# A change to a kernel

A Trainium2 kernel in Tile for eight cores. Each change is traced through the code before it is run; then its result is given, and at the end why.

## The inputs

From the reference program:

~~~python
kernel_name = 'mk_seq_postln_d1_jaxref_r4_8d1ddb'
~~~

The reference program's inputs, by name, type and shape, before any split over the cores:

~~~text
L0_attn_x: bfloat16 [4, 1024, 512]
L0_attn_Wq: bfloat16 [512, 1024]
L0_attn_Wk: bfloat16 [512, 256]
L0_attn_Wv: bfloat16 [512, 256]
L0_attn_Wo: bfloat16 [1024, 512]
L0_attn_lambda_q1: bfloat16 [32]
L0_attn_lambda_k1: bfloat16 [32]
L0_attn_lambda_q2: bfloat16 [32]
L0_attn_lambda_k2: bfloat16 [32]
L0_attn_gn_w: bfloat16 [1024]
L0_attn_gn_b: bfloat16 [1024]
L0_ffn_W_up: bfloat16 [2048, 512]
L0_ffn_W_gate: bfloat16 [2048, 512]
L0_ffn_W_down: bfloat16 [512, 2048]
~~~

## The kernel

This version passes the check below.

~~~python
import math
import ml_dtypes
import numpy as np
import concourse.bass as bass
import concourse.tile as tile
from concourse import mybir
BF = mybir.dt.bfloat16
F32 = mybir.dt.float32
I32 = mybir.dt.int32
ACT = mybir.ActivationFunctionType
ALU = mybir.AluOpType
AX = mybir.AxisListType
ENG = mybir.EngineType
GROUP = [list(range(8))]
T = 1024
SCALE = 1.0 / math.sqrt(32.0)
RL_LO = 1e-30
RL_HI = 1e20
def input_shard_spec():
    j = ("core_b", "hbm")
    r = ("core_a", "core_b", "hbm")
    return {
        "L0_attn_Wq": (None, j),
        "L0_attn_Wk": (None, j),
        "L0_attn_Wv": (None, j),
        "L0_attn_gn_w": (j,),
        "L0_attn_gn_b": (j,),
        "L0_ffn_W_up": (r, None),
        "L0_ffn_W_gate": (r, None),
        "L0_ffn_W_down": (None, r),
    }
def _tables():
    d = np.arange(128) % 32
    inv = 1.0 / 10000.0 ** ((d // 2) * 2 / 32.0)
    ang = inv[:, None] * np.arange(T)[None, :]
    cossin = np.concatenate([np.cos(ang), np.sin(ang)], axis=1)
    rot = np.zeros((128, 128), np.float32)
    for p in range(0, 128, 2):
        rot[p + 1, p] = -1.0
        rot[p, p + 1] = 1.0
    ident = np.eye(128, dtype=np.float32)
    blk = np.kron(np.eye(2), np.ones((64, 64))).astype(np.float32) / 64.0
    bf = ml_dtypes.bfloat16
    return cossin.astype(bf), np.concatenate([rot, ident], axis=1).astype(bf), blk
def kernel(tc, ins, outs):
    nc = tc.nc
    x = ins["L0_attn_x"]
    out = outs[0]
    cossin_np, rotid_np, blk_np = _tables()
    cs_d = nc.inline_tensor(cossin_np, name="cs_tab")
    ri_d = nc.inline_tensor(rotid_np, name="ri_tab")
    bo_d = nc.inline_tensor(blk_np, name="bo_tab")
    with (
        tc.tile_pool(name="const", bufs=1) as cp,
        tc.tile_pool(name="big", bufs=5) as bp,
        tc.tile_pool(name="work", bufs=2) as wp,
        tc.tile_pool(name="psS", bufs=3, space=bass.MemoryType.PSUM) as psS,
        tc.tile_pool(name="psM", bufs=2, space=bass.MemoryType.PSUM) as psM,
        tc.manual_schedule(engines={ENG.PE, ENG.Activation, ENG.Pool, ENG.DVE}),
    ):
        pid = nc.sync.partition_id()
        xt = [bp.tile([128, 8, 512], BF, tag="big", name=f"x{b}") for b in range(2)]
        xsrc = [x[bass.ds((pid // 4) * 2 + b, 1), :, :].rearrange("o (n p) d -> p (o n) d", p=128) for b in range(2)]
        cs_src = cs_d[:, :].rearrange("p (c t) -> p c t", c=2)
        rotid = cp.tile([128, 256], BF, name="rotid")
        rot = rotid[:, 0:128]
        ident = rotid[:, 128:256]
        wk1 = cp.tile([128, 4, 64], BF, name="wk1")
        wq = cp.tile([128, 4, 256], BF, name="wq")
        wv = cp.tile([128, 4, 64], BF, name="wv")
        cs = cp.tile([128, 2, T], BF, name="cs")
        wnat = bp.tile([128, 4, 1024], BF, tag="big", name="wnat")
        wu_n = wnat[:, 0, :].rearrange("p (n d) -> p n d", n=2)
        wg_n = wnat[:, 1, :].rearrange("p (n d) -> p n d", n=2)
        wd_n = wnat[:, 2, :].rearrange("p (n d) -> p n d", n=4)
        lam4 = cp.tile([128, 4, 32], BF, name="lam4")
        gnwb = cp.tile([128, 2, 2], BF, name="gnwb")
        bones = cp.tile([128, 128], F32, name="bones")
        wo = cp.tile([128, 8, 512], BF, name="wo")
        xres = cp.tile([128, 4, 512], BF, name="xres")
        nc.scalar.dma_start(out=rotid[:], in_=ri_d[:, :])
        nc.scalar.dma_start(out=wk1[:], in_=ins["L0_attn_Wk"][:, :].rearrange("(k p) f -> p k f", p=128))
        nc.scalar.dma_start(out=wq[:], in_=ins["L0_attn_Wq"][:, :].rearrange("(k p) f -> p k f", p=128))
        def load_x(b, n0):
            for n in range(n0, n0 + 4, 2):
                nc.sync.dma_start(out=xt[b][:, n : n + 2, :], in_=xsrc[b][:, n : n + 2, :])
        load_x(0, 0)
        nc.sync.dma_start(out=cs[:, :, 0:512], in_=cs_src[:, :, 0:512])
        nc.sync.dma_start(out=wv[:], in_=ins["L0_attn_Wv"][:, :].rearrange("(k p) f -> p k f", p=128))
        load_x(0, 4)
        nc.sync.dma_start(out=cs[:, :, 512:T], in_=cs_src[:, :, 512:T])
        for n, k in enumerate(("q1", "k1", "q2", "k2")):
            nc.sync.dma_start(out=lam4[:, n, :], in_=ins["L0_attn_lambda_" + k][None, :].to_broadcast([128, 32]))
        nc.sync.dma_start(out=wu_n, in_=ins["L0_ffn_W_up"][:, :].rearrange("(n p) d -> p n d", p=128))
        nc.sync.dma_start(out=wg_n, in_=ins["L0_ffn_W_gate"][:, :].rearrange("(n p) d -> p n d", p=128))
        nc.sync.dma_start(out=wd_n, in_=ins["L0_ffn_W_down"][:, :].rearrange("(n p) e -> p n e", p=128))
        load_x(1, 0)
        load_x(1, 4)
        nc.sync.dma_start(out=gnwb[:, 0, :], in_=ins["L0_attn_gn_w"][:].rearrange("(b p) -> p b", p=128))
        nc.sync.dma_start(out=gnwb[:, 1, :], in_=ins["L0_attn_gn_b"][:].rearrange("(b p) -> p b", p=128))
        nc.sync.dma_start(out=bones[:], in_=bo_d[:, :])
        nc.sync.dma_start(out=wo[:], in_=ins["L0_attn_Wo"][:, :].rearrange("(k p) d -> p k d", p=128))
        nc.sync.dma_start(out=xres[:], in_=x[:, bass.ds(pid * 128, 128), :].rearrange("b p d -> p b d"))
        warm = cp.tile([128, 512], BF, name="warm")
        nc.vector.memset(warm[:], 0.0)
        neghalf = cp.tile([128, 2], F32, name="neghalf")
        nc.gpsimd.memset(neghalf[:], -0.5)
        onesf = cp.tile([128, 128], F32, name="onesf")
        nc.gpsimd.memset(onesf[:], 1.0 / (2048 * 512))
        one1 = cp.tile([128, 1], F32, name="one1")
        nc.gpsimd.memset(one1[:], 1.0)
        vaug = []
        for b in range(2):
            va = cp.tile([128, 8, 65], BF, name=f"va{b}")
            nc.gpsimd.memset(va[:, :, 64:65], 1.0)
            vaug.append(va)
        wk = cp.tile([128, 4, 2, 64], BF, name="wk")
        for c in range(2):
            nc.vector.tensor_copy(out=wk[:, :, c, :], in_=wk1[:])
        pwarm = psS.tile([128, 2, 512], F32, tag="S", name="pwarm")
        for n in range(10):
            nc.tensor.matmul(pwarm[:, n % 2, :], lhsT=warm[:, 0:128], rhs=warm[:], start=True, stop=True)
        qk = [cp.tile([128, 3, T], BF, name=f"qr{b}") for b in range(2)]
        class Project:
            def __init__(self, b):
                self.b = b
                self.xT = bp.tile([128, 4, T], BF, tag="big", name=f"xT{b}")
                self.state = {}
            def xpose(self, n, act=False):
                b = self.b
                pt = psM.tile([128, 4, 128], BF, tag="m", name=f"pt{b}_{n}")
                for k in range(4):
                    nc.tensor.transpose(pt[:, k, :], xt[b][:, n, k * 128 : (k + 1) * 128], ident)
                dst = self.xT[:, :, n * 128 : (n + 1) * 128]
                if act:
                    nc.scalar.copy(out=dst, in_=pt[:])
                else:
                    nc.vector.tensor_copy(out=dst, in_=pt[:])
            def proj(self, h, blk, dense=False):
                b = self.b
                if dense:
                    pp = psS.tile([128, 2, 512], F32, tag="S", name=f"pp{b}{h}{blk}")
                    dst, rdst = pp[:, 0, :], pp[:, 1, :]
                else:
                    pp = psM.tile([128, 512], F32, tag="m", name=f"pp{b}{h}{blk}")
                    dst, rdst = pp[:], None
                for k in range(4):
                    w = wk[:, k, :, :] if blk == 2 else wq[:, k, blk * 128 : (blk + 1) * 128]
                    nc.tensor.matmul(dst, lhsT=w, rhs=self.xT[:, k, h * 512 : (h + 1) * 512], start=(k == 0), stop=(k == 3))
                qs = wp.tile([128, 512], BF, tag="qs", bufs=3, name=f"qs{b}{h}{blk}")
                if dense:
                    nc.scalar.copy(out=qs[:], in_=dst)
                else:
                    nc.vector.tensor_copy(out=qs[:], in_=dst)
                t1 = wp.tile([128, 512], BF, tag="t1", name=f"t1{b}{h}{blk}")
                eng = nc.vector if b == 0 else nc.gpsimd
                eng.tensor_tensor(out=t1[:], in0=qs[:], in1=cs[:, 0, h * 512 : h * 512 + 512], op=ALU.mult)
                self.state[h, blk] = (qs, t1, rdst)
            def rope(self, h, blk):
                b, qr = self.b, qk[self.b]
                qs, t1, pr = self.state.pop((h, blk))
                if pr is None:
                    prt = psM.tile([128, 512], F32, tag="m", name=f"pr{b}{h}{blk}")
                    pr = prt[:]
                nc.tensor.matmul(pr, lhsT=rot, rhs=qs[:], start=True, stop=True)
                t2 = wp.tile([128, 512], BF, tag="t2", name=f"t2{b}{h}{blk}")
                nc.vector.tensor_tensor(out=t2[:], in0=pr, in1=cs[:, 1, h * 512 : h * 512 + 512], op=ALU.mult)
                nc.vector.tensor_tensor(out=qr[:, blk, h * 512 : (h + 1) * 512], in0=t1[:], in1=t2[:], op=ALU.add)
            def vproj(self, h):
                b = self.b
                pv = psM.tile([128, 4, 64], F32, tag="m", name=f"pv{b}{h}")
                for n in range(4):
                    for k in range(4):
                        nc.tensor.matmul(pv[:, n, :], lhsT=self.xT[:, k, (4 * h + n) * 128 : (4 * h + n + 1) * 128], rhs=wv[:, k, :], start=(n == 0 and k == 0), stop=(k == 3), skip_group_check=True)
                nc.vector.tensor_copy(out=vaug[b][:, 4 * h : 4 * h + 4, 0:64], in_=pv[:])
            def half_dense(self, h):
                for n in range(4):
                    self.xpose(4 * h + n, act=n % 2 == 1)
                self.proj(h, 2, True)
                self.proj(h, 0, True)
                self.rope(h, 2)
                self.proj(h, 1, True)
                self.rope(h, 0)
                self.vproj(h)
                self.rope(h, 1)
            def half_units(self, h):
                u = [lambda n=n: self.xpose(4 * h + n) for n in range(4)]
                u.append(lambda: self.proj(h, 2))
                u.append(lambda: self.vproj(h))
                u.append(lambda: self.rope(h, 2))
                u.append(lambda: self.proj(h, 0))
                u.append(lambda: self.rope(h, 0))
                u.append(lambda: self.proj(h, 1))
                u.append(lambda: self.rope(h, 1))
                return u
        W = {}
        W["part"] = cp.tile([128, 3], F32, name="wpart")
        def ternary_abs(n):
            nc.scalar.activation(out=wnat[:, 3, :], in_=wnat[:, n, :], func=ACT.Abs, accum_out=W["part"][:, n : n + 1])
        def ternary_gather():
            allp = cp.tile([128, 8, 3], F32, name="allp")
            with tc.collective(replica_groups=GROUP, shared_outs=[allp[:]], sems=1) as cc:
                (s0,) = cc.sems
                inc = cc.remote_dma_broadcast_einops(allp[:], W["part"][:], remote_sem=s0, repeat="R p f -> S p R f")
                cc.wait_inc(s0, inc, acquire=[allp[:]])
            W["allp"] = allp
        def ternary_scale():
            tot = cp.tile([128, 3], F32, name="wtot")
            nc.vector.tensor_reduce(out=tot[:], in_=W["allp"][:].rearrange("p r f -> p f r"), axis=AX.X, op=ALU.add)
            pw = psM.tile([128, 512], F32, tag="m", name="pw")
            nc.tensor.matmul(pw[:, 0:3], lhsT=onesf[:], rhs=tot[:], start=True, stop=True)
            sc = cp.tile([128, 3], F32, name="wsc")
            nc.vector.tensor_scalar(out=sc[:], in0=pw[:, 0:3], scalar1=1e-8, scalar2=None, op0=ALU.add)
            th = cp.tile([128, 2, 3], F32, name="wth")
            nc.vector.tensor_scalar(out=th[:, 0, :], in0=sc[:], scalar1=0.5, scalar2=None, op0=ALU.mult)
            nc.vector.tensor_scalar(out=th[:, 1, :], in0=sc[:], scalar1=-0.5, scalar2=None, op0=ALU.mult)
            ssum = cp.tile([128, 1], F32, name="ssum")
            nc.vector.tensor_tensor(out=ssum[:], in0=sc[:, 1:2], in1=sc[:, 2:3], op=ALU.mult)
            nc.vector.tensor_tensor(out=ssum[:], in0=ssum[:], in1=th[:, 0, 0:1], op=ALU.mult)
            W["th"], W["ssum"] = th, ssum
            W["wsend"] = bp.tile([128, 3072], BF, tag="big", name="wsend")
        def ternary_quant(n, half):
            sl = slice(half * 512, half * 512 + 512)
            w, c, th = wnat[:, n, sl], wnat[:, 3, sl], W["th"]
            nc.vector.tensor_scalar(out=c, in0=w, scalar1=th[:, 1, n : n + 1], scalar2=None, op0=ALU.is_lt)
            nc.vector.scalar_tensor_tensor(out=w, in0=w, scalar=th[:, 0, n : n + 1], in1=c, op0=ALU.is_gt, op1=ALU.subtract)
        def ternary_pose(n, half):
            tq = wnat[:, n, :]
            na, nb = (2, 4) if n < 2 else (4, 2)
            ws = W["wsend"][:, n * 1024 : (n + 1) * 1024].rearrange("p (k a c) -> p a k c", k=nb, a=na)
            ni = na // 2
            pt = psM.tile([128, ni, nb, 128], BF, tag="m", name=f"wtp{n}{half}")
            for i in range(ni):
                for k in range(nb):
                    s = ((half * ni + i) * nb + k) * 128
                    nc.tensor.transpose(pt[:, i, k, :], tq[:, s : s + 128], ident)
            nc.vector.tensor_copy(out=ws[:, half * ni : (half + 1) * ni, :, :], in_=pt[:])
        def ternary_send():
            wall = cp.tile([128, 8, 3072], BF, name="wall")
            with tc.collective(replica_groups=GROUP, shared_outs=[wall[:]], sems=1) as cc:
                (s0,) = cc.sems
                inc = cc.remote_dma_broadcast_einops(wall[:], W["wsend"][:], remote_sem=s0, repeat="R p f -> S p R f")
                cc.wait_inc(s0, inc, acquire=[wall[:]])
            W["wall"] = wall
        OTs = [bp.tile([128, 2, T], BF, tag="OT", bufs=2, name=f"OT{b}") for b in range(2)]
        bst = [cp.tile([128, 2, 2, 6], F32, name=f"bst{b}") for b in range(2)]
        rls = [cp.tile([128, 16, 4], F32, name=f"rl{b}") for b in range(2)]
        Os = {}
        seen = [set(), set()]
        steps = []
        for b in range(2):
            for i in (range(8), (4, 5, 6, 7, 3, 2, 1, 0))[b]:
                for blk in range(2):
                    for j0 in range(0, i + 1, 4):
                        steps.append((b, i, blk, j0, min(4, i + 1 - j0)))
        NS = len(steps)
        Stile, etile, accs = {}, {}, {}
        def scores(u):
            b, i, blk, j0, n = steps[u]
            qr = qk[b]
            S = [psS.tile([128, 2, 512], F32, tag="S", name=f"S{u}_{p}") for p in range(2)]
            for jj in range(n):
                j = j0 + jj
                for rg in range(4):
                    ps = slice(rg * 32, rg * 32 + 32)
                    nc.tensor.matmul(
                        S[rg // 2][:, rg % 2, jj * 128 : (jj + 1) * 128],
                        lhsT=qr[ps, 2, j * 128 : (j + 1) * 128],
                        rhs=qr[ps, blk, i * 128 : (i + 1) * 128],
                        start=True, stop=True, skip_group_check=True,
                    )
            Stile[u] = S
        def exps(u, p):
            b, i, blk, j0, n = steps[u]
            e = wp.tile([128, 2, 512], BF, tag="e", bufs=6, name=f"e{u}_{p}")
            nc.scalar.activation(out=e[:, :, 0 : n * 128], in_=Stile[u][p][:, :, 0 : n * 128], func=ACT.Exp, scale=SCALE)
            if j0 + n == i + 1:
                dg = e[:, :, (n - 1) * 128 : n * 128]
                nc.gpsimd.affine_select(out=dg, in_=dg, pattern=[[0, 2], [1, 128]], compare_op=ALU.is_ge, fill=0.0, base=0, channel_multiplier=-1)
            etile[u, p] = e
        def av(u, p):
            b, i, blk, j0, n = steps[u]
            if j0 == 0 and p == 0:
                accs[b, i, blk] = psM.tile([128, 4, 65], F32, tag="m", name=f"acc{b}{i}{blk}")
            acc = accs[b, i, blk]
            e = etile.pop((u, p))
            for jj in range(n):
                for m in range(2):
                    nc.tensor.matmul(
                        acc[:, 2 * p + m, :],
                        lhsT=e[:, m, jj * 128 : (jj + 1) * 128],
                        rhs=vaug[b][:, j0 + jj, :],
                        start=(j0 == 0 and jj == 0 and p == 0 and m == 0),
                        stop=(j0 + jj == i),
                        skip_group_check=True,
                    )
            if p == 1 and j0 + n == i + 1:
                finish_block(b, i, blk, acc)
        def finish_block(b, i, blk, acc):
            if blk == 0:
                Os[b, i] = wp.tile([128, 2, 128], BF, tag="O", bufs=3, name=f"O{b}{i}")
            O = Os[b, i]
            rl = rls[b][:, 2 * i + blk, :]
            nc.vector.reciprocal(out=rl, in_=acc[:, :, 64])
            nrm = wp.tile([128, 2, 2, 64], F32, tag="nrm", name=f"nrm{b}{i}{blk}")
            nc.vector.tensor_tensor(out=nrm[:].rearrange("p a m f -> p (a m) f"), in0=acc[:, :, 0:64], in1=rl[:, :, None].to_broadcast([128, 4, 64]), op=ALU.mult)
            nc.vector.scalar_tensor_tensor(
                out=O[:, blk, :].rearrange("p (a f) -> p a f", a=2),
                in0=nrm[:, :, 1, :], scalar=nlam[:, 0:1], in1=nrm[:, :, 0, :], op0=ALU.mult, op1=ALU.add,
            )
        def transpose_O(b, i):
            O, OT = Os.pop((b, i)), OTs[b]
            po = psM.tile([128, 2, 128], BF, tag="m", name=f"po{b}{i}")
            for blk in range(2):
                nc.tensor.transpose(po[:, blk, :], O[:, blk, :], ident)
            nc.vector.tensor_copy(out=OT[:, :, i * 128 : (i + 1) * 128], in_=po[:])
            seen[b].add(i)
            q = i // 4
            if all(4 * q + r in seen[b] for r in range(4)):
                for blk in range(2):
                    nc.vector.bn_stats(out=bst[b][:, blk, q, :], in_=OT[:, blk, q * 512 : (q + 1) * 512])
        def guard(b):
            ext = cp.tile([128, 2], F32, name=f"ext{b}")
            flat = rls[b][:].rearrange("p a m -> p (a m)")
            nc.vector.tensor_reduce(out=ext[:, 0:1], in_=flat, axis=AX.X, op=ALU.min)
            nc.vector.tensor_reduce(out=ext[:, 1:2], in_=flat, axis=AX.X, op=ALU.max)
            nc.vector.tensor_scalar(out=ext[:, 0:1], in0=ext[:, 0:1], scalar1=RL_LO, scalar2=None, op0=ALU.is_lt)
            bad = cp.tile([128, 1], F32, name=f"bad{b}")
            nc.vector.scalar_tensor_tensor(out=bad[:], in0=ext[:, 1:2], scalar=RL_HI, in1=ext[:, 0:1], op0=ALU.is_gt, op1=ALU.add)
            pb = psM.tile([1, 1], F32, tag="m", name=f"pb{b}")
            nc.tensor.matmul(pb[:], lhsT=bad[:], rhs=one1[:], start=True, stop=True)
            flag = cp.tile([1, 1], I32, name=f"flag{b}")
            nc.vector.tensor_copy(out=flag[:], in_=pb[:])
            rv = nc.values_load(flag[0:1, 0:1], skip_runtime_bounds_check_because="only compared with zero")
            with tc.If(rv > 0):
                exact_attention(b)
        def exact_attention(b):
            qr, va, OT = qk[b], vaug[b], OTs[b]
            qflat = qr[:].rearrange("p c t -> p (c t)")
            OTflat = OT[:].rearrange("p c t -> p (c t)")
            sx = bp.tile([128, T], F32, tag="big", name=f"xs{b}")
            xe = bp.tile([128, 2, T], BF, tag="big", name=f"xe{b}")
            msk = bp.tile([128, 2 * T], F32, tag="big", name=f"xk{b}")
            mx = wp.tile([128, 1], F32, tag="xm", bufs=1, name=f"xm{b}")
            rl = wp.tile([128, 4], F32, tag="xrl", bufs=1, name=f"xrl{b}")
            nrm = wp.tile([128, 2, 2, 64], F32, tag="xn", bufs=1, name=f"xn{b}")
            O = wp.tile([128, 128], BF, tag="xO", bufs=1, name=f"xO{b}")
            qsel = wp.tile([128, 128], BF, tag="xq", bufs=1, name=f"xq{b}")
            nc.gpsimd.memset(msk[:], 0.0)
            nc.gpsimd.affine_select(out=msk[:], in_=msk[:], pattern=[[-1, 2 * T]], compare_op=ALU.is_ge, fill=-3.0e38, base=T, channel_multiplier=1)
            with tc.For_i(0, 2) as blk:
                with tc.For_i(0, 8) as i:
                    acc = psM.tile([128, 4, 65], F32, tag="m", name=f"xacc{b}")
                    nc.vector.tensor_copy(out=qsel[:], in_=qflat[:, bass.ds(blk * T + i * 128, 128)])
                    for rg in range(4):
                        ps = slice(rg * 32, rg * 32 + 32)
                        for h in range(2):
                            Sx = psM.tile([128, 512], F32, tag="m", name=f"xS{b}{rg}{h}")
                            nc.tensor.matmul(Sx[:], lhsT=qsel[ps, :], rhs=qr[ps, 2, h * 512 : (h + 1) * 512], start=True, stop=True)
                            nc.vector.tensor_tensor(out=sx[:, h * 512 : (h + 1) * 512], in0=Sx[:], in1=msk[:, bass.ds(T - i * 128 + h * 512, 512)], op=ALU.add)
                        nc.vector.tensor_reduce(out=mx[:], in_=sx[:], axis=AX.X, op=ALU.max)
                        nc.vector.tensor_scalar(out=sx[:], in0=sx[:], scalar1=mx[:, 0:1], scalar2=None, op0=ALU.subtract)
                        nc.scalar.activation(out=xe[:, 0, :], in_=sx[:], func=ACT.Exp, scale=SCALE)
                        pt = psM.tile([128, 8, 128], BF, tag="m", name=f"xp{b}{rg}")
                        for j in range(8):
                            nc.tensor.transpose(pt[:, j, :], xe[:, 0, j * 128 : (j + 1) * 128], ident)
                        nc.vector.tensor_copy(out=xe[:, 1, :], in_=pt[:].rearrange("p a b -> p (a b)"))
                        for j in range(8):
                            nc.tensor.matmul(acc[:, rg, :], lhsT=xe[:, 1, j * 128 : (j + 1) * 128], rhs=va[:, j, :], start=(rg == 0 and j == 0), stop=(j == 7), skip_group_check=True)
                    nc.vector.reciprocal(out=rl[:], in_=acc[:, :, 64])
                    nc.vector.tensor_tensor(out=nrm[:].rearrange("p a m f -> p (a m) f"), in0=acc[:, :, 0:64], in1=rl[:, :, None].to_broadcast([128, 4, 64]), op=ALU.mult)
                    nc.vector.scalar_tensor_tensor(
                        out=O[:].rearrange("p (a f) -> p a f", a=2),
                        in0=nrm[:, :, 1, :], scalar=nlam[:, 0:1], in1=nrm[:, :, 0, :], op0=ALU.mult, op1=ALU.add,
                    )
                    po = psM.tile([128, 128], BF, tag="m", name=f"xpo{b}")
                    nc.tensor.transpose(po[:], O[:], ident)
                    nc.vector.tensor_copy(out=OTflat[:, bass.ds(blk * T + i * 128, 128)], in_=po[:])
            for q in range(2):
                for blk in range(2):
                    nc.vector.bn_stats(out=bst[b][:, blk, q, :], in_=OT[:, blk, q * 512 : (q + 1) * 512])
        def group_norm_send(b):
            OT = OTs[b]
            mv = cp.tile([128, 2, 2], F32, name=f"mv{b}")
            for blk in range(2):
                nc.vector.bn_aggr(out=mv[:, blk, :], in_=bst[b][:, blk, :, :].rearrange("p a b -> p (a b)"))
            sq = cp.tile([128, 2, 1], F32, name=f"sq{b}")
            nc.vector.tensor_tensor(out=sq[:], in0=mv[:, :, 0:1], in1=mv[:, :, 0:1], op=ALU.mult)
            nc.vector.tensor_tensor(out=mv[:, :, 1:2], in0=mv[:, :, 1:2], in1=sq[:], op=ALU.add)
            pg = psM.tile([128, 512], F32, tag="m", name=f"pg{b}")
            nc.tensor.matmul(pg[:, 0:4], lhsT=bones[:], rhs=mv[:].rearrange("p a b -> p (a b)"), start=True, stop=True)
            gs = cp.tile([128, 2, 2], F32, name=f"gs{b}")
            nc.vector.tensor_copy(out=gs[:].rearrange("p a b -> p (a b)"), in_=pg[:, 0:4])
            gv = cp.tile([128, 2], F32, name=f"gv{b}")
            nc.vector.tensor_tensor(out=gv[:], in0=gs[:, :, 0], in1=gs[:, :, 0], op=ALU.mult)
            nc.vector.tensor_tensor(out=gv[:], in0=gs[:, :, 1], in1=gv[:], op=ALU.subtract)
            nc.vector.tensor_scalar(out=gv[:], in0=gv[:], scalar1=1e-5, scalar2=None, op0=ALU.add)
            nc.gpsimd.tensor_tensor(out=gv[:], in0=gv[:], in1=neghalf[:], op=ALU.pow)
            ga = cp.tile([128, 2], F32, name=f"ga{b}")
            nc.vector.tensor_tensor(out=ga[:], in0=gv[:], in1=gn08[:, 0, :], op=ALU.mult)
            gc = cp.tile([128, 2], F32, name=f"gc{b}")
            nc.vector.tensor_tensor(out=gc[:], in0=gs[:, :, 0], in1=ga[:], op=ALU.mult)
            nc.vector.tensor_tensor(out=gc[:], in0=gn08[:, 1, :], in1=gc[:], op=ALU.subtract)
            snd = bp.tile([128, 8, 256], BF, tag="snd", bufs=2, name=f"snd{b}")
            for blk in range(2):
                nc.vector.tensor_scalar(
                    out=snd[:, :, blk * 128 : (blk + 1) * 128],
                    in0=OT[:, blk, :].rearrange("p (r t) -> p r t", r=8),
                    scalar1=ga[:, blk : blk + 1], scalar2=gc[:, blk : blk + 1], op0=ALU.mult, op1=ALU.add,
                )
            rcv = cp.tile([128, 8, 256], BF, name=f"rcv{b}")
            col = tc.collective(replica_groups=GROUP, shared_outs=[rcv[:]], sems=1)
            cc = col.__enter__()
            (s0,) = cc.sems
            inc = cc.remote_dma_broadcast_einops(rcv[:], snd[:], remote_sem=s0, rearrange="R p S f -> S p R f")
            rcvs[b] = rcv
            def arrive():
                cc.wait_inc(s0, inc, acquire=[rcv[:]])
                col.__exit__(None, None, None)
            return arrive
        rcvs = {}
        def layernorm(u, o, nm):
            st = wp.tile([128, 6], F32, tag="lnst", name=f"lnst{nm}")
            nc.vector.bn_stats(out=st[:], in_=u)
            mv = wp.tile([128, 2], F32, tag="lnmv", name=f"lnmv{nm}")
            nc.vector.bn_aggr(out=mv[:], in_=st[:])
            rs = wp.tile([128, 1], F32, tag="lnrs", name=f"lnrs{nm}")
            nc.vector.tensor_scalar(out=rs[:], in0=mv[:, 1:2], scalar1=1e-5, scalar2=None, op0=ALU.add)
            nc.gpsimd.tensor_tensor(out=rs[:], in0=rs[:], in1=neghalf[:, 0:1], op=ALU.pow)
            nc.vector.tensor_scalar(out=o, in0=u, scalar1=mv[:, 0:1], scalar2=rs[:, 0:1], op0=ALU.subtract, op1=ALU.mult)
        class Ffn:
            def __init__(self, b):
                self.b = b
                self.x1 = cp.tile([128, 2, 512], BF, name=f"x1{b}")
                self.x1T = cp.tile([128, 4, 256], BF, name=f"x1T{b}")
                self.hid = None
                self.y2 = cp.tile([128, 2, 512], BF, name=f"y2{b}")
                self.oall = {}
            def wo_half(self, g, half):
                b, rcv = self.b, rcvs[self.b]
                W["open"] = half == 0
                if half == 0:
                    self.py = psM.tile([128, 512], F32, tag="m", name=f"py{b}{g}")
                for k in range(4 * half, 4 * half + 4):
                    s, blk = g * 4 + k // 2, k % 2
                    nc.tensor.matmul(self.py[:], lhsT=rcv[:, s, blk * 128 : (blk + 1) * 128], rhs=wo[:, k, :], start=(k == 0), stop=(k == 7))
                if half == 1:
                    u = wp.tile([128, 512], F32, tag="u", name=f"u{b}{g}")
                    nc.vector.tensor_tensor(out=u[:], in0=self.py[:], in1=xres[:, 2 * g + b, :], op=ALU.add)
                    layernorm(u[:], self.x1[:, g, :], f"a{b}{g}")
            def pose(self, g):
                b = self.b
                pt = psM.tile([128, 4, 128], BF, tag="m", name=f"px{b}{g}")
                for k in range(4):
                    nc.tensor.transpose(pt[:, k, :], self.x1[:, g, k * 128 : (k + 1) * 128], ident)
                nc.vector.tensor_copy(out=self.x1T[:, :, g * 128 : (g + 1) * 128], in_=pt[:])
            def expert(self, r, eb, dense):
                b, wall, th_ = self.b, W["wall"], W["th"]
                if self.hid is None:
                    self.hid = bp.tile([128, 16, 256], BF, tag="big", name=f"hid{b}")
                nb = 2 if dense else 1
                N = nb * 256
                if dense:
                    pu = psS.tile([128, 2, 512], F32, tag="S", name=f"pu{b}{r}")
                else:
                    pu = psM.tile([128, 2, 256], F32, tag="m", name=f"pu{b}{r}{eb}")
                for w in range(2):
                    for q in range(nb):
                        for k in range(4):
                            o = w * 1024 + k * 256 + (eb + q) * 128
                            nc.tensor.matmul(
                                pu[:, w, q * 256 : (q + 1) * 256], lhsT=wall[:, r, o : o + 128], rhs=self.x1T[:, k, :],
                                start=(k == 0 and (dense or w == 0) and (q == 0)), stop=(k == 3), skip_group_check=True,
                            )
                th = wp.tile([128, 512], F32, tag="th", name=f"th{b}{r}{eb}")
                nc.scalar.activation(out=th[:, 0:N], in_=pu[:, 0, :], func=ACT.Tanh, scale=th_[:, 0, 0:1])
                ug = wp.tile([128, 512], F32, tag="ug", name=f"ug{b}{r}{eb}")
                nc.vector.scalar_tensor_tensor(out=ug[:, 0:N], in0=th[:, 0:N], scalar=1.0, in1=pu[:, 0, :], op0=ALU.add, op1=ALU.mult)
                nc.vector.tensor_tensor(out=self.hid[:, 2 * r + eb : 2 * r + eb + nb, :].rearrange("p a t -> p (a t)"), in0=ug[:, 0:N], in1=pu[:, 1, :], op=ALU.mult)
            def down(self, g, quarter):
                b, wall = self.b, W["wall"]
                if quarter == 0:
                    self.pd = psM.tile([128, 512], F32, tag="m", name=f"pd{b}{g}")
                for k in range(4 * quarter, 4 * quarter + 4):
                    nc.tensor.matmul(self.pd[:], lhsT=self.hid[:, k, g * 128 : (g + 1) * 128], rhs=wall[:, k // 2, 2048 + (k % 2) * 512 : 2048 + (k % 2) * 512 + 512], start=(k == 0), stop=(k == 15))
                if quarter == 3:
                    z = wp.tile([128, 512], F32, tag="u", name=f"z{b}{g}")
                    nc.vector.scalar_tensor_tensor(out=z[:], in0=self.pd[:], scalar=W["ssum"][:, 0:1], in1=self.x1[:, g, :], op0=ALU.mult, op1=ALU.add)
                    layernorm(z[:], self.y2[:, g, :], f"b{b}{g}")
            def gather_out(self, g):
                oall = bp.tile([128, 8, 512], BF, tag="big", name=f"oall{self.b}{g}")
                col = tc.collective(replica_groups=GROUP, shared_outs=[oall[:]], sems=1)
                cc = col.__enter__()
                (s0,) = cc.sems
                inc = cc.remote_dma_broadcast_einops(oall[:], self.y2[:, g, :], remote_sem=s0, repeat="R p f -> S p R f")
                def store():
                    cc.wait_inc(s0, inc, acquire=[oall[:]])
                    col.__exit__(None, None, None)
                    nc.sync.dma_start(out=out[2 * g + self.b, :, :].rearrange("(r p) d -> p r d", p=128), in_=oall[:])
                return store
        P0, P1 = Project(0), Project(1)
        P0.half_dense(0)
        lprod = cp.tile([128, 2, 32], F32, name="lprod")
        lsum = cp.tile([128, 2], F32, name="lsum")
        lexp = cp.tile([128, 2], F32, name="lexp")
        nlam = cp.tile([128, 1], F32, name="nlam")
        gn08 = cp.tile([128, 2, 2], F32, name="gn08")
        def lambdas():
            nc.vector.tensor_tensor(out=lprod[:], in0=lam4[:, 0:4:2, :], in1=lam4[:, 1:4:2, :], op=ALU.mult)
            nc.vector.tensor_reduce(out=lsum[:], in_=lprod[:], axis=AX.X, op=ALU.add)
            nc.scalar.activation(out=lexp[:], in_=lsum[:], func=ACT.Exp)
            nc.vector.tensor_tensor(out=nlam[:], in0=lexp[:, 1:2], in1=lexp[:, 0:1], op=ALU.subtract)
            nc.vector.tensor_scalar(out=nlam[:], in0=nlam[:], scalar1=-0.2, scalar2=None, op0=ALU.add)
        ffn0, ffn1 = Ffn(0), Ffn(1)
        fill = [(0, f) for f in P0.half_units(1)]
        body = P1.half_units(0) + P1.half_units(1)
        tern = [ternary_scale]
        for n in range(3):
            for h in range(2):
                tern.append(lambda n=n, h=h: ternary_quant(n, h))
            for h in range(2):
                tern.append(lambda n=n, h=h: ternary_pose(n, h))
        tern.append(ternary_send)
        mix = []
        bi = ti = 0
        while bi < len(body) or ti < len(tern):
            if ti * len(body) <= bi * len(tern) and ti < len(tern):
                mix.append(tern[ti])
                ti += 1
            else:
                mix.append(body[bi])
                bi += 1
        fill += [(8, f) for f in mix]
        late = []
        def pop(u):
            for q in (fill,) if W.get("open") else (late, fill):
                if q and q[0][0] <= u:
                    q.pop(0)[1]()
                    return True
            return False
        def ends_block(st):
            return st[3] + st[4] == st[1] + 1
        scores(0)
        arrive = [None, None]
        for u in range(NS):
            b, i, blk, j0, n = steps[u]
            exps(u, 0)
            exps(u, 1)
            if u == 0:
                lambdas()
            if 1 <= u <= 3:
                ternary_abs(u - 1)
            if u == 5:
                ternary_gather()
            if u == 20:
                nc.vector.tensor_scalar(out=gn08[:], in0=gnwb[:], scalar1=0.8, scalar2=None, op0=ALU.mult)
            if u + 1 < NS:
                scores(u + 1)
            if u < 24:
                pop(u)
            elif late:
                pop(u)
            if u > 0:
                av(u - 1, 1)
                pb, pi, pblk = steps[u - 1][:3]
                if pblk == 1 and ends_block(steps[u - 1]):
                    late.append((u + 1, lambda pb=pb, pi=pi: transpose_O(pb, pi)))
            if u == 26:
                assert not late and not fill
                guard(0)
                arrive[0] = group_norm_send(0)
            if u == 30:
                arrive[0]()
                fill += [(0, lambda g=g, h=h: ffn0.wo_half(g, h)) for g in range(2) for h in range(2)]
                fill += [(0, lambda: ffn0.pose(0)), (0, lambda: ffn0.pose(1))]
                fill += [(0, lambda r=r, e=e: ffn0.expert(r, e, False)) for r in range(8) for e in range(2)]
            if u < 24 or (u < NS - 8 and fill):
                pop(u)
                if u < 24:
                    lim = 6 if u <= 6 else 22
                    while len([f for f in fill if f[0] <= u]) > max(0, 2 * (lim - u)):
                        pop(u)
            av(u, 0)
        av(NS - 1, 1)
        while late:
            pop(NS)
        transpose_O(1, 0)
        guard(1)
        arrive[1] = group_norm_send(1)
        while fill:
            pop(NS)
        for g in range(2):
            for q in range(4):
                ffn0.down(g, q)
        arrive[1]()
        for g in range(2):
            for h in range(2):
                ffn1.wo_half(g, h)
        ffn0.gather_out(0)()
        ffn0.gather_out(1)()
        ffn1.pose(0)
        ffn1.pose(1)
        for r in range(8):
            ffn1.expert(r, 0, True)
        for g in range(2):
            for q in range(4):
                ffn1.down(g, q)
            ffn1.gather_out(g)()
~~~

## The check

Each version is built for the chip and then run in the instruction-level simulator with its race detector on. The run must end, and the outputs must be finite and agree with the reference within bounds. A version can fail by a data race, a semaphore race, a deadlock, NaN or inf, wrong values, a read of memory that it has not written, or a refusal by the build. The simulator fills memory that was never written with NaN and refuses most reads of bytes that still belong to an earlier tile. Tile gives a tile its slot at its first write; tiles of one tag take their slots in the order in which the code first writes them, while other ready work may be reordered; a deadlock over slots is found when the kernel is built. The race detector takes semaphore waits and drains, with what follows from them, as order. Queue order serves between TensorE's matmuls and transposes, except in the row-tile case below; on another engine it does not order a compute instruction's write after an earlier compute instruction's read, whatever the distance. It also counts as data races, when nothing orders them, two engines on one PSUM bank and 32-partition quadrant, reads included; two matmuls from different row tiles of one tiling mode into one bank and quadrant; and two Pool instructions in which different Q7 cores both read or both write the same 16 partitions, the cores being counted from each operand's start partition. A wait on an engine's compute instruction covers its earlier compute instructions. Most reads of SBUF or PSUM bytes last written under another tensor's name are refused, padding included.

## Change 1, to the kernel above

~~~diff
--- before.py
+++ after.py
@@ -128,10 +128,11 @@
                 self.state = {}
             def xpose(self, n, act=False):
                 b = self.b
-                pt = psM.tile([128, 4, 128], BF, tag="m", name=f"pt{b}_{n}")
-                for k in range(4):
-                    nc.tensor.transpose(pt[:, k, :], xt[b][:, n, k * 128 : (k + 1) * 128], ident)
-                dst = self.xT[:, :, n * 128 : (n + 1) * 128]
+                pt = psM.tile([128, 2, 4, 128], BF, tag="m", name=f"pt{b}_{n}")
+                for a in range(2):
+                    for k in range(4):
+                        nc.tensor.transpose(pt[:, a, k, :], xt[b][:, n + a, k * 128 : (k + 1) * 128], ident)
+                dst = self.xT[:, :, n * 128 : (n + 2) * 128].rearrange("p k (a c) -> p a k c", a=2)
                 if act:
                     nc.scalar.copy(out=dst, in_=pt[:])
                 else:
@@ -174,8 +175,8 @@
                         nc.tensor.matmul(pv[:, n, :], lhsT=self.xT[:, k, (4 * h + n) * 128 : (4 * h + n + 1) * 128], rhs=wv[:, k, :], start=(n == 0 and k == 0), stop=(k == 3), skip_group_check=True)
                 nc.vector.tensor_copy(out=vaug[b][:, 4 * h : 4 * h + 4, 0:64], in_=pv[:])
             def half_dense(self, h):
-                for n in range(4):
-                    self.xpose(4 * h + n, act=n % 2 == 1)
+                self.xpose(4 * h)
+                self.xpose(4 * h + 2, act=True)
                 self.proj(h, 2, True)
                 self.proj(h, 0, True)
                 self.rope(h, 2)
@@ -184,7 +185,7 @@
                 self.vproj(h)
                 self.rope(h, 1)
             def half_units(self, h):
-                u = [lambda n=n: self.xpose(4 * h + n) for n in range(4)]
+                u = [lambda n=n: self.xpose(4 * h + 2 * n) for n in range(2)]
                 u.append(lambda: self.proj(h, 2))
                 u.append(lambda: self.vproj(h))
                 u.append(lambda: self.rope(h, 2))
@@ -224,17 +225,16 @@
             w, c, th = wnat[:, n, sl], wnat[:, 3, sl], W["th"]
             nc.vector.tensor_scalar(out=c, in0=w, scalar1=th[:, 1, n : n + 1], scalar2=None, op0=ALU.is_lt)
             nc.vector.scalar_tensor_tensor(out=w, in0=w, scalar=th[:, 0, n : n + 1], in1=c, op0=ALU.is_gt, op1=ALU.subtract)
-        def ternary_pose(n, half):
+        def ternary_pose(n):
             tq = wnat[:, n, :]
             na, nb = (2, 4) if n < 2 else (4, 2)
             ws = W["wsend"][:, n * 1024 : (n + 1) * 1024].rearrange("p (k a c) -> p a k c", k=nb, a=na)
-            ni = na // 2
-            pt = psM.tile([128, ni, nb, 128], BF, tag="m", name=f"wtp{n}{half}")
-            for i in range(ni):
+            pt = psM.tile([128, na, nb, 128], BF, tag="m", name=f"wtp{n}")
+            for i in range(na):
                 for k in range(nb):
-                    s = ((half * ni + i) * nb + k) * 128
+                    s = (i * nb + k) * 128
                     nc.tensor.transpose(pt[:, i, k, :], tq[:, s : s + 128], ident)
-            nc.vector.tensor_copy(out=ws[:, half * ni : (half + 1) * ni, :, :], in_=pt[:])
+            nc.vector.tensor_copy(out=ws, in_=pt[:])
         def ternary_send():
             wall = cp.tile([128, 8, 3072], BF, name="wall")
             with tc.collective(replica_groups=GROUP, shared_outs=[wall[:]], sems=1) as cc:
@@ -272,7 +272,7 @@
             Stile[u] = S
         def exps(u, p):
             b, i, blk, j0, n = steps[u]
-            e = wp.tile([128, 2, 512], BF, tag="e", bufs=6, name=f"e{u}_{p}")
+            e = wp.tile([128, 2, 512], BF, tag="e", bufs=7, name=f"e{u}_{p}")
             nc.scalar.activation(out=e[:, :, 0 : n * 128], in_=Stile[u][p][:, :, 0 : n * 128], func=ACT.Exp, scale=SCALE)
             if j0 + n == i + 1:
                 dg = e[:, :, (n - 1) * 128 : n * 128]
@@ -301,13 +301,14 @@
                 Os[b, i] = wp.tile([128, 2, 128], BF, tag="O", bufs=3, name=f"O{b}{i}")
             O = Os[b, i]
             rl = rls[b][:, 2 * i + blk, :]
-            nc.vector.reciprocal(out=rl, in_=acc[:, :, 64])
+            ac = wp.tile([128, 4, 65], F32, tag="ac", bufs=2, name=f"ac{b}{i}{blk}")
+            nc.vector.tensor_copy(out=ac[:], in_=acc[:])
+            nc.vector.reciprocal(out=rl, in_=ac[:, :, 64])
+            cf = wp.tile([128, 4], F32, tag="cf", name=f"cf{b}{i}{blk}")
+            nc.vector.tensor_tensor(out=cf[:], in0=rl, in1=lamrow[:], op=ALU.mult)
             nrm = wp.tile([128, 2, 2, 64], F32, tag="nrm", name=f"nrm{b}{i}{blk}")
-            nc.vector.tensor_tensor(out=nrm[:].rearrange("p a m f -> p (a m) f"), in0=acc[:, :, 0:64], in1=rl[:, :, None].to_broadcast([128, 4, 64]), op=ALU.mult)
-            nc.vector.scalar_tensor_tensor(
-                out=O[:, blk, :].rearrange("p (a f) -> p a f", a=2),
-                in0=nrm[:, :, 1, :], scalar=nlam[:, 0:1], in1=nrm[:, :, 0, :], op0=ALU.mult, op1=ALU.add,
-            )
+            nc.gpsimd.tensor_tensor(out=nrm[:].rearrange("p a m f -> p (a m) f"), in0=ac[:, :, 0:64], in1=cf[:, :, None].to_broadcast([128, 4, 64]), op=ALU.mult)
+            nc.gpsimd.tensor_tensor(out=O[:, blk, :].rearrange("p (a f) -> p a f", a=2), in0=nrm[:, :, 0, :], in1=nrm[:, :, 1, :], op=ALU.add)
         def transpose_O(b, i):
             O, OT = Os.pop((b, i)), OTs[b]
             po = psM.tile([128, 2, 128], BF, tag="m", name=f"po{b}{i}")
@@ -379,7 +380,7 @@
             for q in range(2):
                 for blk in range(2):
                     nc.vector.bn_stats(out=bst[b][:, blk, q, :], in_=OT[:, blk, q * 512 : (q + 1) * 512])
-        def group_norm_send(b):
+        def group_norm(b):
             OT = OTs[b]
             mv = cp.tile([128, 2, 2], F32, name=f"mv{b}")
             for blk in range(2):
@@ -408,6 +409,9 @@
                     in0=OT[:, blk, :].rearrange("p (r t) -> p r t", r=8),
                     scalar1=ga[:, blk : blk + 1], scalar2=gc[:, blk : blk + 1], op0=ALU.mult, op1=ALU.add,
                 )
+            W["snd", b] = snd
+        def norm_send(b):
+            snd = W["snd", b]
             rcv = cp.tile([128, 8, 256], BF, name=f"rcv{b}")
             col = tc.collective(replica_groups=GROUP, shared_outs=[rcv[:]], sems=1)
             cc = col.__enter__()
@@ -504,6 +508,7 @@
         lsum = cp.tile([128, 2], F32, name="lsum")
         lexp = cp.tile([128, 2], F32, name="lexp")
         nlam = cp.tile([128, 1], F32, name="nlam")
+        lamrow = cp.tile([128, 4], F32, name="lamrow")
         gn08 = cp.tile([128, 2, 2], F32, name="gn08")
         def lambdas():
             nc.vector.tensor_tensor(out=lprod[:], in0=lam4[:, 0:4:2, :], in1=lam4[:, 1:4:2, :], op=ALU.mult)
@@ -511,29 +516,15 @@
             nc.scalar.activation(out=lexp[:], in_=lsum[:], func=ACT.Exp)
             nc.vector.tensor_tensor(out=nlam[:], in0=lexp[:, 1:2], in1=lexp[:, 0:1], op=ALU.subtract)
             nc.vector.tensor_scalar(out=nlam[:], in0=nlam[:], scalar1=-0.2, scalar2=None, op0=ALU.add)
+            nc.vector.memset(lamrow[:], 1.0)
+            nc.vector.tensor_copy(out=lamrow[:, 1:4:2], in_=nlam[:].to_broadcast([128, 2]))
         ffn0, ffn1 = Ffn(0), Ffn(1)
         fill = [(0, f) for f in P0.half_units(1)]
-        body = P1.half_units(0) + P1.half_units(1)
-        tern = [ternary_scale]
-        for n in range(3):
-            for h in range(2):
-                tern.append(lambda n=n, h=h: ternary_quant(n, h))
-            for h in range(2):
-                tern.append(lambda n=n, h=h: ternary_pose(n, h))
-        tern.append(ternary_send)
-        mix = []
-        bi = ti = 0
-        while bi < len(body) or ti < len(tern):
-            if ti * len(body) <= bi * len(tern) and ti < len(tern):
-                mix.append(tern[ti])
-                ti += 1
-            else:
-                mix.append(body[bi])
-                bi += 1
-        fill += [(8, f) for f in mix]
+        fill += [(7, f) for f in P1.half_units(0) + P1.half_units(1)]
+        tern = [(8, ternary_scale)] + [(11 + 2 * n, lambda n=n: ternary_pose(n)) for n in range(3)]
         late = []
         def pop(u):
-            for q in (fill,) if W.get("open") else (late, fill):
+            for q in (fill,) if W.get("open") else (late, tern, fill):
                 if q and q[0][0] <= u:
                     q.pop(0)[1]()
                     return True
@@ -542,34 +533,39 @@
             return st[3] + st[4] == st[1] + 1
         scores(0)
         arrive = [None, None]
-        for u in range(NS):
-            b, i, blk, j0, n = steps[u]
-            exps(u, 0)
-            exps(u, 1)
+        for u in range(NS + 1):
+            if u < NS:
+                exps(u, 0)
+                exps(u, 1)
             if u == 0:
                 lambdas()
             if 1 <= u <= 3:
                 ternary_abs(u - 1)
             if u == 5:
                 ternary_gather()
+            if 9 <= u < 15:
+                ternary_quant((u - 9) // 2, (u - 9) % 2)
+            if u == 18:
+                ternary_send()
             if u == 20:
                 nc.vector.tensor_scalar(out=gn08[:], in0=gnwb[:], scalar1=0.8, scalar2=None, op0=ALU.mult)
             if u + 1 < NS:
                 scores(u + 1)
-            if u < 24:
-                pop(u)
-            elif late:
+            if late or tern and tern[0][0] <= u or u < 7:
                 pop(u)
             if u > 0:
+                av(u - 1, 0)
                 av(u - 1, 1)
                 pb, pi, pblk = steps[u - 1][:3]
                 if pblk == 1 and ends_block(steps[u - 1]):
                     late.append((u + 1, lambda pb=pb, pi=pi: transpose_O(pb, pi)))
-            if u == 26:
+            if u == 27:
                 assert not late and not fill
                 guard(0)
-                arrive[0] = group_norm_send(0)
-            if u == 30:
+                group_norm(0)
+            if u == 28:
+                arrive[0] = norm_send(0)
+            if u == 32:
                 arrive[0]()
                 fill += [(0, lambda g=g, h=h: ffn0.wo_half(g, h)) for g in range(2) for h in range(2)]
                 fill += [(0, lambda: ffn0.pose(0)), (0, lambda: ffn0.pose(1))]
@@ -578,15 +574,13 @@
                 pop(u)
                 if u < 24:
                     lim = 6 if u <= 6 else 22
-                    while len([f for f in fill if f[0] <= u]) > max(0, 2 * (lim - u)):
+                    while len([f for f in fill if f[0] <= u]) > max(0, (1 + (u < 7)) * (lim - u)):
                         pop(u)
-            av(u, 0)
-        av(NS - 1, 1)
         while late:
-            pop(NS)
-        transpose_O(1, 0)
+            pop(NS + 1)
         guard(1)
-        arrive[1] = group_norm_send(1)
+        group_norm(1)
+        arrive[1] = norm_send(1)
         while fill:
             pop(NS)
         for g in range(2):
~~~

### Trace

1. Hunks in order.
   - `xpose` puts two row blocks in one psM tile `[128, 2, 4, 128]` BF.
   - `half_dense` and `half_units` call it twice per half.
   - `ternary_pose` takes a whole weight in one psM tile.
   - Tag "e" goes from 6 to 7 bufs.
   - `finish_block` copies `acc` to a new SBUF tile "ac", forms "cf", and does the last two operations on Pool.
   - `group_norm_send` splits into `group_norm` and `norm_send`.
   - `lamrow` is new.
   - `tern` becomes its own queue, with `ternary_quant` at fixed u.
   - The main loop runs to NS, with both `av` calls of step u-1 in trip u.
   - `guard(0)` moves from u == 26 to u == 27, the send to 28 and arrival to 32.
   - The tail loses `av(NS - 1, 1)` and `transpose_O(1, 0)`.

2. Does the larger `pt` fit a bank? 2·4·128 BF is 2048 bytes, which is one 2 KiB bank. `wtp` is na·nb·128 = 1024 BF, also 2048 bytes. PSUM holds 3·2 + 2·1 = 8 banks, as before. Transposes overwrite and nothing else accumulates in those tiles. Both sides of the copy have shape p, 2, 4, 128, and `xT` columns n·128 to (n+2)·128 are split as (a c), so block n+a lands in its own columns. Calls at 4h and 4h+2 cover four blocks. The layout is right.

3. `ternary_pose`: the old s = ((half·ni + i)·nb + k)·128 ran i over ni per half. The new s = (i·nb + k)·128 with i over na gives the same eight values and the same `ws` positions. It needs both quant halves first; step 5 covers that.

4. `finish_block` operands. `ac`, `cf`, `nrm` and `O` are all SBUF, so the Pool operations never name PSUM, which the Trainium skill's PSUM page forbids to GpSimd. `lamrow` is memset to 1.0, then `lamrow[:, 1:4:2]` (columns 1 and 3) takes `nlam`. With index 2a+m, m=1 gets nlam, so O = acc0/l0 + nlam·acc1/l1, as before. `lambdas()` runs at u=0 and the first `finish_block` at u=1. `rl` still holds plain reciprocals, so `guard` reads the same quantity. All operands start at partition 0, so each Pool core stays on its own 16 partitions.

5. Are the queues in time? `steps` gives b=0: i=0..3 two steps each (u 0 to 7), i=4..7 four each (8 to 23). Then b=1: i=4 at 24 to 27, i=5 at 28 to 31, i=6 at 32 to 35, i=7 at 36 to 39, and i=3..0 at 40 to 47. NS = 48.
   - P0 half 1 has 9 units, and the bound at u=6 is 0, so they finish before `scores(8)` at u=7.
   - P1's 18 units are due from 7. The bound is 15 at u=7 and 0 at u=22, so they precede `scores(24)` at u=23.
   - `ternary_scale` is due at 8. `late` is empty there, because i=2 was popped at 7 and i=3 is appended after the pop, so it runs before the quant at u=9.
   - Weight n is quantised at 9+2n and 10+2n, and its pose is due at 11+2n. At u=13 `late` takes the first pop and the end pop takes the pose. `wsend` is full by 15, before the send at 18.

6. "big" slots: x0, wnat, x1, xT0 and xT1 fill five. `wsend`, first written at 11, needs one of them released, and x0's last read is at u≤6. No cycle arises there.

7. "e" tiles: `exps(u)` runs before `av(u - 1)`, so four are live of seven. Space: "ac" adds 2·1040 bytes, "e" adds 2048, and the rest is small. A rough sum is about 207 thousand of about 212,800 bytes, so room remains.

8. psM now, which has two slots of tag "m". `accs[b, i, blk]` is first written when j0 == 0 and lives until `finish_block`. What is open when `guard(0)` is written at u == 27? Trip 27 has just run `av(26, 0)` and `av(26, 1)`. Step 26 is (1, 4, 1, j0=0, n=4). `finish_block` requires `j0 + n == i + 1`, and here 4 is not 5. So acc(1,4,1) stays open; its remaining matmuls and its copy come with step 27, in trip 28.

9. What did the earlier version have open? At u == 26 it had just run `av(25, 1)`. Step 25 is (1, 4, 0, j0=4, n=1), and 4+1 = 5 ends the block. `av(26, 0)` came at the end of that trip, after the guard. No accumulator was open, so both slots were free.

10. What does the guard need now? `pb` takes the second slot and gives it back after the `flag` copy. Then `with tc.If(rv > 0): exact_attention(b)` is built whatever the flag's value.
    - For rg=0, `Sx` (h=0), `Sx` (h=1) and `pt` can pass one after another through the single free slot, each released by its vector read.
    - `acc[:, 0, :]` is then first written and `xacc` takes that slot.
    - `xacc` is accumulated until rg=3 and read by `reciprocal` and the multiply after the rg loop, so it stays.
    - At rg=1, `Sx` needs a slot. Slot one is acc(1,4,1) and slot two is `xacc`.

11. Can either be released first? `xacc` is released only after rg=1 to 3, which need that `Sx`. acc(1,4,1) is released only after `av(27, ·)` and its `tensor_copy` in trip 28, written after the If. An If is scheduled as one unit, and outside instructions cannot be moved into it. The engines are also under `manual_schedule`, so later PE work does not overtake. The three demands on two slots form a cycle that no schedule breaks.

12. Remaining places. `group_norm(0)` needs one slot for `pg`, which alone would fit beside the open accumulator. `assert not late and not fill` at 27 holds: transpose_O(0,7), appended at 24, is popped at 25, and i=4 of b=1 is appended only at 28. At u=32 `wo_half(0,0)` opens `py`. Trip 33 pops its second half first, because `W["open"]` hides `late`, and then `av(32, 0)` opens an accumulator, so at most two are held. `wo_half(1,0)` at 34 sits beside the accumulator of step 34 until the pop at the end of 35, again two. At u=48 transpose_O(1,0) is queued with due 49 and `pop(NS + 1)` takes it. `guard(1)` then finds no accumulator open.

13. Weighing: the arithmetic, layouts and queue timing hold. The one fault is the psM shortage inside the fallback branch of `guard(0)`, certain on every schedule and met while the kernel is built, before any data moves. The forecast is a slot deadlock reported at build.

Verdict before the run: it deadlocks (chance of passing: 4 in 100).

### Result

The version deadlocked.

~~~text
concourse.bass_interp.DeadlockException: Deadlock detected!
Tile xS000_1724 (needed by I-1685, BassTileConditionalBlock from kernel.py::336) is waiting for a slot of tag 'm' of pool 'psM' (bufs=2); only 1 of that tag's slots is held (by acc141_1651), but this control-flow block can't start until as many are free as its body uses.
If the tiles on a line above must be live at the same time, raise bufs= for their tag or give some of them another tag.
Core 0, ins I-1843, InstBNStatsAggregate from kernel.py::387 deadlocked waiting for instruction I-1838, InstBNStats from kernel.py::382 to complete in instruction I-1843
Core 0, ins I-1843, InstBNStatsAggregate from kernel.py::387 deadlocked waiting for instruction I-1840, InstBNStats from kernel.py::382 to complete in instruction I-1843
Core 0, ins I-1843, InstBNStatsAggregate from kernel.py::387 deadlocked waiting for instruction I-1685, BassTileConditionalBlock from kernel.py::336 to start in instruction I-1843
Core 0, ins I-1844, InstBNStatsAggregate from kernel.py::387 deadlocked waiting for instruction I-1843, InstBNStatsAggregate from kernel.py::387 to start in instruction I-1844
Core 0, ins I-1846, InstTensorTensor from kernel.py::389 deadlocked waiting for instruction I-1843, InstBNStatsAggregate from kernel.py::387 to complete in instruction I-1846
Core 0, ins I-1846, InstTensorTensor from kernel.py::389 deadlocked waiting for instruction I-1844, InstBNStatsAggregate from kernel.py::387 to complete in instruction I-1846
Core 0, ins I-1847, InstTensorTensor from kernel.py::390 deadlocked waiting for instruction I-1844, InstBNStatsAggregate from kernel.py::387 to complete in instruction I-1847
Core 0, ins I-1847, InstTensorTensor fr
~~~

## Trying a fix

Steps 8 to 11 of the trace found this fault. The message's `acc141_1651` is the accumulator of step 26, open at `if u == 27:`; the block at line 336, I-1685, is `guard(0)`'s If. The repair here writes that guard with no accumulator open. Trip 26 qualifies, whereas trip 28 has already appended to `late`, which the assert refuses.

~~~diff
--- before.py
+++ after.py
@@ -560,5 +560,5 @@
                 if pblk == 1 and ends_block(steps[u - 1]):
                     late.append((u + 1, lambda pb=pb, pi=pi: transpose_O(pb, pi)))
-            if u == 27:
+            if u == 26:
                 assert not late and not fill
                 guard(0)
~~~

At trip 26 `av(25, 1)` has just closed acc(1,4,0), and step 26 opens its accumulator in trip 27, so both psM slots can go to the If. transpose_O(0,7) was popped at 25 and `fill` emptied by 22, so the assert holds. The three "big" tiles of the fallback have released slots. The send stays at 28 and SBUF is unchanged. The remaining risk is a race or another slot shortage that this deadlock hid; recounting the later trips finds at most two psM tiles held. Chance of passing: 88 in 100.

The patched version passed the check.

The pass confirms that both "m" slots can be free at trip 26 and that no second fault reaches the check; the patched version was not run on a chip. The patch cures the fault. Every hunk stays, except that `guard(0)` and `group_norm(0)` stand one trip earlier than the change put them; `norm_send(0)` stays at 28. `guard(1)` needs no mending, since it is written after the last accumulator closes.

## Why change 1 failed

The rule comes from the message: a control-flow block starts only when as many slots of a tag are free as its body uses for the tiles first written in it; the build counts them whether or not the branch would run. The body of `exact_attention` uses both "m" slots. Before the change the guard stood at 26 with `av(u, 0)` behind it, so step 26 had not yet opened its accumulator.

On a chip. The build stops while the instructions are being ordered, so no program exists and nothing reaches a chip.

The trace in hindsight. The forecast was right, by the true cause. Step 8 decided it: step 26 gives "4 is not 5", so acc(1,4,1) is open at the guard. Step 10 is off in where the wait falls. It lets the first `Sx` tiles through the one free slot and finds the shortage at rg=1. The message stops earlier, at the first `Sx`, because the whole block must find its slots before starting; the body is one slot short either way. Step 11 likewise treats `xacc` as already holding a slot, whereas the message counts a single slot held, by `acc141_1651`, because the block never started. Step 7's "rough sum" for SBUF was an estimate, and step 11's remark on `manual_schedule` rested on behaviour not printed. The pass of the patched version settles the space doubt and the queue timing of steps 5 and 12 for the check. Step 9's comparison, nothing open at 26, holds for the patched version too.

To carry over. When a change moves accumulation steps or a guarded fallback block in the instruction order, list which accumulators of the shared PSUM tag are still unfinished where the If is written, and add as many slots as its body uses, since that many must be free before it starts, even if its branch never runs.
